# A change to a kernel

A Trainium2 kernel in raw Bass. Each change is traced through the code before it is run; then its result is given, and at the end why.

## The reference

~~~python
import numpy as np
import jax
import jax.numpy as jnp
def _softmax(x, axis=-1):
    return jax.nn.softmax(x, axis=axis)
def _gelu(x):
    return jax.nn.gelu(x, approximate=True)
def _silu(x):
    return jax.nn.silu(x)
def _sigmoid(x):
    return jax.nn.sigmoid(x)
def _layernorm(x, axis=-1, eps=1e-05):
    m = jnp.mean(x, axis=axis, keepdims=True)
    v = jnp.var(x, axis=axis, keepdims=True)
    return (x - m) / jnp.sqrt(v + eps)
def _scatter_add(tgt, idx, src, axis=0):
    return tgt.at[idx].add(src)
def _segment_sum(src, seg, n):
    return jax.ops.segment_sum(src, seg, n)
kernel_name = 'mk_seq_postln_d1_jaxref_r8_24fc2b'
def setup_inputs(seed: int=0):
    np.random.seed(seed)
    _w = jnp.asarray
    def _L0_attn_setup():
        import jax, jax.numpy as jnp
        import numpy as np
        D_MODEL = 128
        D_INNER = 256
        D_STATE = 16
        D_CONV = 4
        DT_RANK = 64
        BATCH = 2
        SEQ = 128
        def _silu(v):
            return v * jax.nn.sigmoid(v)
        key = jax.random.key(seed)
        ks = jax.random.split(key, 8)
        s = 0.02
        return {'x': jax.random.normal(ks[0], (BATCH, SEQ, D_MODEL), jnp.float32), 'norm_w': jnp.ones((D_MODEL,), jnp.float32), 'in_proj_w': jax.random.normal(ks[1], (2 * D_INNER, D_MODEL), jnp.float32) * s, 'conv_w': jax.random.normal(ks[2], (D_INNER, 1, D_CONV), jnp.float32) * s, 'conv_b': jnp.zeros((D_INNER,), jnp.float32), 'x_proj_w': jax.random.normal(ks[3], (DT_RANK + 2 * D_STATE, D_INNER), jnp.float32) * s, 'dt_proj_w': jax.random.normal(ks[4], (D_INNER, DT_RANK), jnp.float32) * s, 'dt_proj_b': jnp.zeros((D_INNER,), jnp.float32), 'A_log': jnp.log(jnp.broadcast_to(jnp.arange(1, D_STATE + 1, dtype=jnp.float32), (D_INNER, D_STATE))), 'D': jnp.ones((D_INNER,), jnp.float32), 'out_proj_w': jax.random.normal(ks[5], (D_MODEL, D_INNER), jnp.float32) * s}
    _L0_attn_in = _L0_attn_setup()
    def _L0_ffn_setup():
        import jax, jax.numpy as jnp
        import numpy as np
        DIM = 128
        HIDDEN = 384
        SCALE = 1.0 / 127.0
        def _dequant(w_int, dtype):
            return w_int.astype(dtype) * jnp.asarray(SCALE, dtype)
        key = jax.random.key(seed)
        k_x, k_g, k_u, k_d = jax.random.split(key, 4)
        x = jax.random.normal(k_x, (4, 256, DIM), dtype=jnp.float32)
        w_gate = jax.random.randint(k_g, (HIDDEN, DIM), -127, 128, dtype=jnp.int32)
        w_up = jax.random.randint(k_u, (HIDDEN, DIM), -127, 128, dtype=jnp.int32)
        w_down = jax.random.randint(k_d, (DIM, HIDDEN), -127, 128, dtype=jnp.int32)
        return {'x': x, 'w_gate': w_gate, 'w_up': w_up, 'w_down': w_down}
    _L0_ffn_in = _L0_ffn_setup()
    _d = {'L0_attn_x': _L0_attn_in['x'], 'L0_attn_norm_w': _L0_attn_in['norm_w'], 'L0_attn_in_proj_w': _L0_attn_in['in_proj_w'], 'L0_attn_conv_w': _L0_attn_in['conv_w'], 'L0_attn_conv_b': _L0_attn_in['conv_b'], 'L0_attn_x_proj_w': _L0_attn_in['x_proj_w'], 'L0_attn_dt_proj_w': _L0_attn_in['dt_proj_w'], 'L0_attn_dt_proj_b': _L0_attn_in['dt_proj_b'], 'L0_attn_A_log': _L0_attn_in['A_log'], 'L0_attn_D': _L0_attn_in['D'], 'L0_attn_out_proj_w': _L0_attn_in['out_proj_w'], 'L0_ffn_w_gate': _L0_ffn_in['w_gate'], 'L0_ffn_w_up': _L0_ffn_in['w_up'], 'L0_ffn_w_down': _L0_ffn_in['w_down']}
    _x0 = _d['L0_attn_x']
    _d['L0_attn_x'] = jax.random.normal(jax.random.fold_in(jax.random.key(seed), 1), (8, 512, 128), dtype=_x0.dtype)
    del _x0
    return _d
def reference(L0_attn_x, L0_attn_norm_w, L0_attn_in_proj_w, L0_attn_conv_w, L0_attn_conv_b, L0_attn_x_proj_w, L0_attn_dt_proj_w, L0_attn_dt_proj_b, L0_attn_A_log, L0_attn_D, L0_attn_out_proj_w, L0_ffn_w_gate, L0_ffn_w_up, L0_ffn_w_down):
    def _L0_attn_ref(x, norm_w, in_proj_w, conv_w, conv_b, x_proj_w, dt_proj_w, dt_proj_b, A_log, D, out_proj_w):
        import jax, jax.numpy as jnp
        import numpy as np
        D_MODEL = 128
        D_INNER = 256
        D_STATE = 16
        D_CONV = 4
        DT_RANK = 64
        BATCH = 2
        SEQ = 128
        def _silu(v):
            return v * jax.nn.sigmoid(v)
        b, l, d = x.shape
        x_copy = x
        h = x * jax.lax.rsqrt(jnp.mean(x * x, axis=-1, keepdims=True) + 1e-05) * norm_w
        x_and_res = h @ in_proj_w.T
        xs, res = jnp.split(x_and_res, 2, axis=-1)
        xc = jnp.transpose(xs, (0, 2, 1))
        xc = jax.lax.conv_general_dilated(xc, conv_w, window_strides=(1,), padding=[(D_CONV - 1, 0)], feature_group_count=D_INNER, dimension_numbers=('NCH', 'OIH', 'NCH'))
        xc = xc + conv_b[None, :, None]
        u = _silu(jnp.transpose(xc, (0, 2, 1)))
        A = -jnp.exp(A_log)
        x_dbl = u @ x_proj_w.T
        delta, Bm, Cm = jnp.split(x_dbl, [DT_RANK, DT_RANK + D_STATE], axis=-1)
        delta = jax.nn.softplus(delta @ dt_proj_w.T + dt_proj_b)
        deltaA = jnp.exp(jnp.einsum('bld,dn->bldn', delta, A))
        deltaB_u = (delta * u)[..., None] * Bm[:, :, None, :]
        def step(state, inp):
            dA, dBu, c = inp
            state = dA * state + dBu
            y = jnp.einsum('bdn,bn->bd', state, c)
            return (state, y)
        init = jnp.zeros((b, D_INNER, D_STATE), dtype=u.dtype)
        _, ys = jax.lax.scan(step, init, (jnp.transpose(deltaA, (1, 0, 2, 3)), jnp.transpose(deltaB_u, (1, 0, 2, 3)), jnp.transpose(Cm, (1, 0, 2))))
        y = jnp.transpose(ys, (1, 0, 2)) + u * D
        y = y * _silu(res)
        return y @ out_proj_w.T + x_copy
    def _L0_ffn_ref(x, w_gate, w_up, w_down):
        import jax, jax.numpy as jnp
        import numpy as np
        DIM = 128
        HIDDEN = 384
        SCALE = 1.0 / 127.0
        def _dequant(w_int, dtype):
            return w_int.astype(dtype) * jnp.asarray(SCALE, dtype)
        wg = _dequant(w_gate, x.dtype)
        wu = _dequant(w_up, x.dtype)
        wd = _dequant(w_down, x.dtype)
        gate = jnp.einsum('bsd,hd->bsh', x, wg)
        up = jnp.einsum('bsd,hd->bsh', x, wu)
        h = jax.nn.silu(gate) * up
        return jnp.einsum('bsh,dh->bsd', h, wd)
    x = L0_attn_x
    x = _layernorm(x + _L0_attn_ref(x, L0_attn_norm_w, L0_attn_in_proj_w, L0_attn_conv_w, L0_attn_conv_b, L0_attn_x_proj_w, L0_attn_dt_proj_w, L0_attn_dt_proj_b, L0_attn_A_log, L0_attn_D, L0_attn_out_proj_w), axis=-1)
    x = _layernorm(x + _L0_ffn_ref(x, L0_ffn_w_gate, L0_ffn_w_up, L0_ffn_w_down), axis=-1)
    return x
_drawn_inputs = setup_inputs
def setup_inputs(seed=0):
    import zlib
    import numpy as np
    out = dict(_drawn_inputs(seed))
    spreads = {'L0_attn_norm_w': (1.0, 0.6),
     'L0_attn_conv_b': (0.0, 0.8),
     'L0_attn_dt_proj_b': (0.0, 0.8),
     'L0_attn_D': (1.0, 0.6)}
    factors = {'L0_attn_in_proj_w': 8.0,
     'L0_attn_conv_w': 8.0,
     'L0_attn_x_proj_w': 8.0,
     'L0_attn_dt_proj_w': 8.0,
     'L0_attn_A_log': 8.0,
     'L0_attn_out_proj_w': 8.0}
    for name, (base, spread) in spreads.items():
        noise = np.random.default_rng([zlib.crc32(name.encode()), seed]).standard_normal(out[name].shape)
        drawn = base * np.exp(spread * noise) if base else spread * noise
        out[name] = jnp.asarray(drawn.astype(out[name].dtype))
    for name, factor in factors.items():
        out[name] = (out[name] * factor).astype(out[name].dtype)
    return out
~~~

## The kernel

This version passes the check below. Parts that the changes do not touch are left out, as marked.

~~~python
import concourse.bass as bass
from concourse import mybir
from contextlib import ExitStack
def mamba_swiglu_postln(nc, x, norm_w, in_w, conv_w, conv_b, xp_w, dt_w, dt_b, a_log, d_skip, out_w,
                        gate_w, up_w, down_w, out):
    f32, f32r, i32 = mybir.dt.float32, mybir.dt.float32r, mybir.dt.int32
    ALU, ACT, AX = mybir.AluOpType, mybir.ActivationFunctionType, mybir.AxisListType
    P = 128
    B, T, M = x.shape
    TILES = T // P
    DI = out_w.shape[1]
    HALVES = DI // P
    NS = a_log.shape[1]
    R = dt_w.shape[1]
    TAPS = conv_w.shape[2]
    NL = 4
    DB = P // NL
    BLOCKS = P // DB
    CHUNKS = NS // NL
    QUADS = HALVES * CHUNKS
    GROUPS = BLOCKS * QUADS
    HID = gate_w.shape[0] // P
    XB = R + NS
    XC = XB + NS
    WSCALE = 1.0 / 127.0
    SILU2 = WSCALE * WSCALE * WSCALE / 2
    EPS = 1e-5
    DECAYS = 3
    ctx = ExitStack()
    with ctx:
        def sb(name, shape, dt=f32):
            return ctx.enter_context(nc.sbuf_tensor(name, shape, dt))
        def pair(name, shape, dt=f32):
            return [sb(f"{name}{i}", shape, dt) for i in range(2)]
        def pb(name):
            return ctx.enter_context(nc.psum_tensor(name, [P, T], f32))
        def sem(name):
            return ctx.enter_context(nc.semaphore(name))
# ... lines 39 to 57 left out
        gather = sb("gather", [P, DB])
        spread = sb("spread", [P, BLOCKS, P])
        powm = sb("powm", [P, B * TILES])
        x_all = sb("x_all", [P, B * TILES, M])
        x_ss = sb("x_ss", [P, B * TILES])
        x_ms = sb("x_ms", [P, B * TILES])
        x_rs = sb("x_rs", [P, B * TILES])
# ... lines 65 to 68 left out
        xd = pair("xd", [XC, T])
# ... lines 70 to 74 left out
        y_out = pair("y_out", [P, TILES, M])
# ... lines 76 to 80 left out
        def room(buf):
            flat, at = buf.rearrange("p c t -> p (c t)"), [0]
            def cut(rows, cols, dt=f32):
                at[0] += cols
                assert at[0] <= BLOCKS * T
                return flat[0:rows, at[0] - cols:at[0]].bitcast(dt)
            return cut
# ... lines 88 to 101 left out
        r1 = sb("r1", [P, TILES, M])
        st1 = sb("st1", [P, TILES, 6])
        mv1 = sb("mv1", [P, TILES, 2])
        ve1 = sb("ve1", [P, TILES])
        nm1 = sb("nm1", [P, TILES])
        nmr1 = sb("nmr1", [P, TILES])
        rs1 = sb("rs1", [P, TILES])
        x1 = sb("x1", [P, TILES, M])
        x1_t = sb("x1_t", [M, T])
        g_th = sb("g_th", [P, 2, T])
        g_act = sb("g_act", [P, HID, T])
        st2 = sb("st2", [P, TILES, 6])
        mv2 = sb("mv2", [P, TILES, 2])
        ve2 = sb("ve2", [P, TILES])
        nm2 = sb("nm2", [P, TILES])
        nmr2 = sb("nmr2", [P, TILES])
        rs2 = sb("rs2", [P, TILES])
        decay_ps = [pb(f"decay_ps{i}") for i in range(DECAYS)]
# ... lines 120 to 131 left out
        consts0 = sem("consts0")
        ident_ready = sem("ident_ready")
        consts = sem("consts")
        pad_ready = sem("pad_ready")
        in_scaled = sem("in_scaled")
        wt_turned = sem("wt_turned")
        wt_taken = sem("wt_taken")
# ... lines 139 to 149 left out
        taken = [sem(f"taken{i}") for i in range(3)]
# ... lines 151 to 171 left out
        g_ready = sem("g_ready")
        ln1_step = sem("ln1_step")
        mv1_ready = sem("mv1_ready")
        ve1_ready = sem("ve1_ready")
        shift1_ready = sem("shift1_ready")
        rs1_ready = sem("rs1_ready")
        x1_ready = sem("x1_ready")
        r1_taken = sem("r1_taken")
        g_th_ready = sem("g_th_ready")
        ln2_step = sem("ln2_step")
        mv2_ready = sem("mv2_ready")
        ve2_ready = sem("ve2_ready")
        shift2_ready = sem("shift2_ready")
        rs2_ready = sem("rs2_ready")
        y_free = [sem(f"y_free{i}") for i in range(2)]
        PLAN = [["C", "S", "h", "xs0", "proj"],
                ["C", "S", "xs1", "res0"],
                ["C", "res1", "S", "xd"],
                ["C", "S", "z0", "z1", "x1"],
                ["C", "S", "gate0", "up0", "gate1", "up1", "gate2"],
                ["C", "S", "up2", "b0", "b1"],
                ["C", "S", "down", "b2", "b3"],
                ["C", "S"]]
        BANK = {"h": 0, "xs0": 1, "proj": 2, "xs1": 0, "res0": 2, "res1": 1, "xd": 0, "z0": 2, "z1": 1, "x1": 0,
                "gate0": 1, "up0": 2, "gate1": 0, "up1": 1, "gate2": 2, "up2": 0, "b0": 1, "b1": 2,
                "down": 0, "b2": 1, "b3": 2}
        ALL_JOBS = [name for quad in PLAN for name in quad if name in BANK]
        OUT_JOBS = [n for n in ALL_JOBS if n in ("proj", "x1", "down") or n[:-1] in ("gate", "up")]
        IN_JOBS = [n for n in ALL_JOBS if n not in OUT_JOBS]
        HEAD_JOBS = ["h", "xs0", "xs1", "res0", "xd", "res1", "z0", "z1", "b1", "b0", "b2", "b3"]
        def jobs_of(k):
            return HEAD_JOBS if k < 0 else IN_JOBS if k < 1 else OUT_JOBS if k > B - 2 else ALL_JOBS
        class Iteration:
            def __init__(self, k0, ahead=0):
                self.k0, self.ahead = k0, ahead
                self.scan = 0 <= k0 < B
                self.ins = k0 < B - 1
                self.outs = k0 > 0
                self.now, self.next = k0 % 2, (k0 + 1) % 2
                self.names = jobs_of(k0)
                earlier = [n for k in range(-1, k0) for n in jobs_of(k)]
                self.before = [sum(BANK[n] == b for n in earlier) for b in range(3)]
            def count(self, each, batch, n):
                return each * (self.k0 + batch) + n + each * self.ahead
            def wait(self, eng, s, each, batch, n):
                if each * (self.k0 + batch) + n > 0:
                    eng.wait_ge(s, self.count(each, batch, n))
            def job_count(self, name, less=0):
                mine = [n for n in self.names if BANK[n] == BANK[name]]
                at = self.before[BANK[name]] + mine.index(name) + 1 - less
                return at, at + sum(b == BANK[name] for b in BANK.values()) * self.ahead
            def wait_full(self, eng, name):
                eng.wait_ge(full[BANK[name]], self.job_count(name)[1])
            def wait_taken(self, eng, name):
                eng.wait_ge(taken[BANK[name]], self.job_count(name)[1])
            def wait_free(self, eng, name):
                at, value = self.job_count(name, 1)
                if at > 0:
                    eng.wait_ge(taken[BANK[name]], value)
            def ps(self, name):
                return dense_ps[BANK[name]]
            def take(self, ins, name):
                ins.then_inc(taken[BANK[name]], 1)
        def run(eng, iteration):
            for k in (-1, 0):
                iteration(Iteration(k))
            with eng.Fori(0, (B - 2) // 2) as i:
                for k in (1, 2):
                    iteration(Iteration(k, 2 * i))
            for k in (B - 1, B):
                iteration(Iteration(k))
        block = ctx.enter_context(nc.Block())
        @block.sync
        def _(sp):
            for s in y_free:
                sp.sem_inc(s, 16)
            xv = x.rearrange("b (i t) m -> t (b i) m", t=P)
            sp.dma_start(x_all[:, 0:TILES, :], xv[:, 0:TILES, :]).then_inc(ld_x0, 16)
            sp.dma_start(xp_raw[:, :], xp_w).then_inc(ld_xp, 16)
            sp.dma_start(dt_raw[:, :, :], dt_w.rearrange("(h d) r -> d h r", h=HALVES)).then_inc(ld_xp, 16)
            sp.dma_start(x_all[:, TILES:, :], xv[:, TILES:, :]).then_inc(ld_x, 16)
            sp.dma_start(gate_raw[:, :, :], gate_w.rearrange("(b h) m -> h b m", h=P)).then_inc(ld_ffn, 16)
            sp.dma_start(up_raw[:, :, :], up_w.rearrange("(b h) m -> h b m", h=P)).then_inc(ld_ffn, 16)
            sp.dma_start(down_raw[:, :], down_w).then_inc(ld_ffn, 16)
            y_rows = out.rearrange("b t m -> (b t) m")
            def replicate(dst, src, h, c, landed):
                rows = src[c * DB:(c + 1) * DB, h, :].unsqueeze(1).broadcast_to([DB, NL, T])
                sp.dma_start(dst[:, h, c, :], rows).then_inc(landed[h][c], 16)
            def iteration(it):
                def value(v):
                    return v if isinstance(v, int) else sp.snap(v)
                if it.ins:
                    halves = [value(it.count(HALVES, 1, h + 1)) for h in range(HALVES)]
                if it.outs:
                    done, row = value(it.job_count("down")[1]), value((it.k0 - 1 + it.ahead) * T)
                if it.ins:
                    if it.k0 == -1:
                        sp.wait_ge(du_ready, halves[0])
                        for c in range(BLOCKS):
                            replicate(du_rep, du, 0, c, du_in)
                    sp.wait_ge(delta_ready, halves[0])
                    for c in range(BLOCKS):
                        replicate(delta_rep, delta, 0, c, delta_in)
                    if it.k0 > -1:
                        sp.wait_ge(du_ready, halves[0])
                        for c in range(BLOCKS):
                            replicate(du_rep, du, 0, c, du_in)
                    sp.wait_ge(du_ready, halves[1])
                    for c in range(BLOCKS):
                        replicate(delta_rep, delta, 1, c, delta_in)
                    for c in range(BLOCKS):
                        replicate(du_rep, du, 1, c, du_in)
                if it.outs:
                    rows = y_rows[row:row + T, :] if isinstance(row, int) else y_rows[bass.ds(row, T), :]
                    sp.wait_ge(taken[BANK["down"]], done)
                    sp.dma_start(rows.rearrange("(i t) m -> t i m", t=P), y_out[it.next][:, :, :]
                                 ).then_inc(y_free[it.next], 16)
            run(sp, iteration)
            for s in y_free:
                sp.wait_ge(s, 16 + 16 * (B // 2))
        @block.tensor
        def _(pe):
# ... lines 294 to 325 left out
            def spread_delta(n):
                if n in (1, 2):
                    pe.wait_ge(wt_taken, 4 + n)
                if n >= DECAYS:
                    pe.wait_ge(scanned, n - DECAYS + 1)
                mm(decay_ps[n % DECAYS][:, :], spread[:, n, :], delta[:, 0, :], start=True, stop=True
                   ).then_inc(delta_spread, 1)
            def spread_c(it, quad):
                it.wait(pe, weighted_ready, QUADS, 0, quad)
                mm(c_ps[:, :], pick[:, CHUNKS + quad % CHUNKS, :], xd[it.now][:, :], start=True, stop=True
                   ).then_inc(c_ready, 1)
# ... lines 337 to 401 left out
            def iteration(it):
                if it.k0 == -1:
                    for name in it.names:
                        if name == "xs0":
                            early_weights()
                            pe.wait_ge(wt_taken, 1)
                        if name == "xs1":
                            pe.wait_ge(wt_taken, 2)
                        if name == "res0":
                            pe.wait_ge(wt_taken, 4)
                        if name == "b1":
                            late_weights()
                            pe.wait_ge(consts, 1)
                        if name == "b0":
                            pe.wait_ge(spread_made, 1)
                            pe.wait_ge(delta_ready, 1)
                            spread_delta(0)
                        job(it, name)
                        if name == "b0":
                            spread_delta(1)
                            spread_delta(2)
                    return
                if it.k0 == 0:
                    spread_delta(DECAYS)
                    pe.wait_ge(skip_ready, 1)
                    pe.wait_ge(wt_taken, 6)
                    pe.wait_ge(late_taken, 2)
                for quad, names in enumerate(PLAN):
                    for name in names:
                        if name == "C":
                            if it.scan:
                                spread_c(it, quad)
                        elif name == "S":
                            if quad > 0 and it.scan:
                                sum_states(it, quad - 1)
                            if quad == 0 and it.outs:
                                sum_states(it, QUADS - 1, -1)
                        elif name in it.names:
                            job(it, name)
            run(pe, iteration)
        @block.scalar
        def _(act):
            A = act.activation
# ... lines 445 to 454 left out
            def exp_decay(it, n):
# ... lines 456 to 463 left out
                col = (q * HALVES + h) * BLOCKS + c
                A(decay_ps[n % DECAYS][:, :], decay_ps[n % DECAYS][:, :] if spread_first else delta_rep[:, h, c, :],
                  ACT.Exp, scale=a_neg[:, col:col + 1]).then_inc(decay_ready, 1)
            def shift_scale(it, mv, mv_ready, ve, nm, ve_ready):
                it.wait(act, mv_ready, 1, -1, 1)
                A(ve[:, :], mv[:, :, 1], ACT.Copy, bias=EPS)
                A(nm[:, :], mv[:, :, 0], ACT.Copy, scale=-1.0).then_inc(ve_ready, 1)
            def normalise(it, dst, r, rs, nmr, shift_ready):
                it.wait(act, shift_ready, 1, -1, 1)
                for i in range(TILES):
                    last = A(dst[:, i, :], r(i), ACT.Identity, scale=rs[:, i:i + 1], bias=nmr[:, i:i + 1])
                return last
            def scale_x(it):
                for i in range(TILES):
                    at = (it.k0 + 1 + it.ahead) * TILES + i
                    xk = x_all[:, at, :] if isinstance(at, int) else x_all[:, bass.ds(at, 1), :]
                    rk = x_rs[:, at:at + 1] if isinstance(at, int) else x_rs[:, bass.ds(at, 1)]
                    last = A(hx[:, i, :], xk, ACT.Copy, scale=rk)
                last.then_inc(hx_ready, 1)
            def silu(it, name, dst, h):
                it.wait_full(act, f"{name}{h}")
                it.take(A(dst[it.next][:, h, :], it.ps(f"{name}{h}")[:, :], ACT.Silu,
                          bias=cb[:, h:h + 1] if name == "xs" else 0.0), f"{name}{h}")
            def z_parts(it, h):
                name = f"z{h}"
                it.wait_full(act, name)
                A(z_abs[:, h, :], it.ps(name)[:, :], ACT.Abs, bias=dtb[:, h:h + 1]).then_inc(z_step, 1)
                it.take(A(z_pos[:, h, :], it.ps(name)[:, :], ACT.Relu, bias=dtb[:, h:h + 1]), name)
            def take_b(it, q):
                it.wait_full(act, f"b{q}")
                it.take(A(b_rep[it.next][:, q, :], it.ps(f"b{q}")[:, :], ACT.Copy), f"b{q}")
            def dense(it, step):
                if it.ins:
# ... lines 497 to 510 left out
                        it.take(A(xd[it.next][:, :], it.ps("xd")[0:XC, :], ACT.Copy), "xd")
# ... lines 512 to 519 left out
                    if step == 18:
                        it.wait(act, z_step, 4, 1, 3)
                        A(z_w[:, :, :], z_e[:, :, :], ACT.Copy, bias=1.0).then_inc(z_step, 1)
                    if step == 19:
                        it.wait(act, prod_ready, QUADS, 0, CHUNKS + 1)
                        it.wait(act, z_step, 4, 1, 4)
                        A(z_wm[:, :, :], z_w[:, :, :], ACT.Copy, bias=-1.0).then_inc(wm_ready, 1)
                    if step == 23:
                        it.wait(act, z_step, 4, 1, 3)
                        A(z_ln[:, :, :], z_e[:, :, :], ACT.Ln, bias=1.0).then_inc(ln_ready, 1)
                    for q, at in enumerate((24, 25, 27, 28)):
                        if step == at:
                            take_b(it, q)
                if it.outs:
                    if step == 7:
                        it.wait_full(act, "proj")
                        it.take(A(r1[:, :, :], it.ps("proj")[:, :].rearrange("p (i m) -> p i m", m=M), ACT.Copy), "proj")
                    if step == 10:
                        shift_scale(it, mv1, mv1_ready, ve1, nm1, ve1_ready)
                    if step == 12:
                        normalise(it, x1, lambda i: r1[:, i, :], rs1, nmr1, shift1_ready).then_inc(x1_ready, 1)
                    if step == 16:
                        it.wait_full(act, "x1")
                        it.take(A(x1_t[:, :], it.ps("x1")[:, :], ACT.Copy), "x1")
                    for b, at in enumerate((19, 20, 21)):
                        if step == at:
                            it.wait_full(act, f"gate{b}")
                            A(g_th[:, b % 2, :], it.ps(f"gate{b}")[:, :], ACT.Tanh, scale=WSCALE / 2
                              ).then_inc(g_th_ready, 1)
                    if step == 29:
                        shift_scale(it, mv2, mv2_ready, ve2, nm2, ve2_ready)
                    if step == 31:
                        act.wait_ge(y_free[it.next], 16 + 16 * ((it.k0 - 1) // 2) + 8 * it.ahead)
                        ps = it.ps("down")
                        it.take(normalise(it, y_out[it.next], lambda i: ps[:, i * P:(i + 1) * P], rs2, nmr2,
                                          shift2_ready), "down")
            def head(it):
                act.wait_ge(rs_ready, 1)
                scale_x(it)
                act.wait_ge(ld_nw, 16)
                it.wait_full(act, "h")
                it.take(A(h_t[:, TAPS - 1:], it.ps("h")[:, :], ACT.Copy, scale=nw[:, 0:1]), "h")
                act.wait_ge(ld_vec, 16 * 3)
                silu(it, "xs", u, 0)
                silu(it, "xs", u, 1)
                silu(it, "res", sres, 0)
                it.wait_full(act, "xd")
                it.take(A(xd[it.next][:, :], it.ps("xd")[0:XC, :], ACT.Copy), "xd")
                silu(it, "res", sres, 1)
                for h in range(HALVES):
                    it.wait_full(act, f"z{h}")
                    A(z_abs[:, h, :], it.ps(f"z{h}")[:, :], ACT.Abs, bias=dtb[:, h:h + 1]).then_inc(z_step, 1)
                    act.wait_ge(z_step, 2 * h + 1)
                    A(z_e[:, h, :], z_abs[:, h, :], ACT.Exp, scale=-1.0).then_inc(z_step, 1)
                    if h == 0:
                        act.wait_ge(wt_turned, 5)
                        A(a_exp[:, :], y_ps[:, 0:CHUNKS * HALVES * BLOCKS], ACT.Exp).then_inc(a_exped, 1)
                    act.wait_ge(z_step, 2 * h + 2)
                    A(z_ln[:, h, :], z_e[:, h, :], ACT.Ln, bias=1.0).then_inc((ln0_ready, ln_ready)[h], 1)
                act.wait_ge(a_ready, 1)
            def late_copies():
                act.wait_ge(wt_turned, 8)
                A(gate_t[:, :, :].rearrange("p b h -> p (b h)"), c_ps[:, 0:HID * P], ACT.Copy).then_inc(late_taken, 1)
                A(out_t[:, :, :].rearrange("p h m -> p (h m)"), y_ps[:, P:(1 + HALVES) * P], ACT.Copy
                  ).then_inc(late_taken, 1)
                for q in (2, 3):
                    take_b(Iteration(-1), q)
            def iteration(it):
                if it.k0 == -1:
                    head(it)
                    return
                if it.scan:
                    exp_decay(it, 0)
                for n in range(GROUPS):
                    if it.scan and n + 1 < GROUPS:
                        exp_decay(it, n + 1)
                    if it.k0 == 0 and n == 1:
                        late_copies()
                    dense(it, n)
            run(act, iteration)
        @block.gpsimd
        def _(pool):
            TT = pool.tensor_tensor
            pool.memset(ident[:], 0.0).then_inc(consts0, 1)
            pool.memset(powm[:, :], -0.5).then_inc(consts0, 1)
            pool.memset(gather[:, :], 1.0).then_inc(consts0, 1)
            pool.memset(pick[:, :, :], 0.0).then_inc(consts0, 1)
            sel = pool.affine_select
            pool.wait_ge(consts0, 4)
            sel(out=ident[:, :], in_=ident[:, :], compare_op=ALU.not_equal, fill=1.0, base=0,
                pattern=[[-1, P]], channel_multiplier=1).then_inc(ident_ready, 1)
# ... lines 611 to 623 left out
            def late_setup():
                pool.wait_ge(ld_ffn, 48)
                pool.tensor_copy(gate_f[:], gate_raw[:]).then_inc(ffn_float, 1)
                pool.tensor_copy(up_f[:], up_raw[:]).then_inc(ffn_float, 1)
                pool.tensor_copy(down_f[:], down_raw[:]).then_inc(ffn_float, 1)
                pool.wait_ge(ms_ready, 2)
                TT(x_rs[:, TILES:], x_ms[:, TILES:], powm[:, TILES:], ALU.pow).then_inc(rs_ready, 1)
            def multiply(it, quad):
                h, q = quad // CHUNKS, quad % CHUNKS
                it.wait(pool, scanned, GROUPS, 0, BLOCKS * (quad - 1))
                if q == 0:
                    for c in range(BLOCKS):
                        it.wait(pool, du_in[h][c], 16, 0, 16)
                if quad == 0:
                    prev = Iteration(it.k0 - 1, it.ahead)
                    prev.wait_taken(pool, "b2")
                    prev.wait_taken(pool, "b3")
                b = b_rep[it.now][:, q, :].unsqueeze(1).broadcast_to([P, BLOCKS, T])
                TT(prod[quad % 2][:, :, :], du_rep[:, h, :, :], b, ALU.mult).then_inc(prod_ready, 1)
            def error(it, h):
                it.wait(pool, wm_ready, 1, 1, 1)
                TT(z_wm[:, h, :], z_e[:, h, :], z_wm[:, h, :], ALU.subtract).then_inc(soft_step, 1)
            def soften(it, h):
                it.wait(pool, ln_ready, 1, 1, 1)
                TT(z_ln[:, h, :], z_ln[:, h, :], z_pos[:, h, :], ALU.add).then_inc(soft_step, 1)
                it.wait(pool, soft_step, 4, 1, 3 + h)
                TT(delta[:, h, :], z_ln[:, h, :], z_wm[:, h, :], ALU.add).then_inc(delta_ready, 1)
            def scale_u(it, h):
                it.wait(pool, delta_ready, HALVES, 1, h + 1)
                if h == HALVES - 1:
                    it.wait(pool, decay_ready, GROUPS, 0, GROUPS)
                TT(du[:, h, :], delta[:, h, :], u[it.next][:, h, :], ALU.mult).then_inc(du_ready, 1)
            def scale_shift(it, ve, nm, ve_ready, rs, nmr, rs_ready_, shift_ready):
                it.wait(pool, ve_ready, 1, -1, 1)
                TT(rs[:, :], ve[:, :], powm[:, 0:TILES], ALU.pow).then_inc(rs_ready_, 1)
                it.wait(pool, rs_ready_, 1, -1, 1)
                TT(nmr[:, :], nm[:, :], rs[:, :], ALU.mult).then_inc(shift_ready, 1)
            def iteration(it):
                if it.k0 == -1:
                    late_setup()
                    error(it, 1)
                    it.wait_taken(pool, "b0")
                    for c in (2, 3):
                        pool.wait_ge(du_in[0][c], 16)
                        TT(prod[0][:, c, :], du_rep[:, 0, c, :], b_rep[0][:, 0, :], ALU.mult
                           ).then_inc(third_ready if c == 2 else prod_ready, 1)
                    return
                for quad in range(1, QUADS):
                    if it.scan:
                        if it.k0 == 0 and quad == 1:
                            pool.wait_ge(first_ready, 2)
                            for c in (0, 1):
                                pool.wait_ge(du_in[0][c], 16)
                        if it.k0 == 0 and quad < CHUNKS:
                            Iteration(-1).wait_taken(pool, f"b{quad}")
                        multiply(it, quad)
                        if it.k0 == 0 and quad == 2:
                            soften(Iteration(-1), 1)
                            scale_u(Iteration(-1), 1)
                    if it.outs and quad == 3:
                        scale_shift(it, ve1, nm1, ve1_ready, rs1, nmr1, rs1_ready, shift1_ready)
                    if it.ins and quad == 5:
                        error(it, 0)
                        error(it, 1)
                    if it.ins and quad == 6:
                        soften(it, 0)
                        scale_u(it, 0)
                    if it.ins and quad == 7:
                        soften(it, 1)
                if it.outs:
                    scale_shift(it, ve2, nm2, ve2_ready, rs2, nmr2, rs2_ready, shift2_ready)
                if it.ins:
                    multiply(Iteration(it.k0 + 1, it.ahead), 0)
                    scale_u(it, 1)
            run(pool, iteration)
        @block.vector
        def _(dve):
            TT, TS, STT = dve.tensor_tensor, dve.tensor_scalar, dve.scalar_tensor_tensor
            def mean_square(n, lo, hi):
                flat = x_all[:, lo:hi, :].rearrange("p t m -> p (t m)")
                TT(x_sq[:, lo * M:hi * M], flat, flat, ALU.mult).then_inc(ms_step, 1)
                dve.wait_ge(ms_step, 2 * n - 1)
                dve.tensor_reduce(out=x_ss[:, lo:hi], in_=x_sq[:, lo * M:hi * M].rearrange("p (t m) -> p t m", m=M),
                                  op=ALU.add, axis=AX.X).then_inc(ms_step, 1)
                dve.wait_ge(ms_step, 2 * n)
                TS(x_ms[:, lo:hi], x_ss[:, lo:hi], 1.0 / M, EPS, ALU.mult, ALU.add).then_inc(ms_ready, 1)
# ... lines 710 to 729 left out
            def late_setup():
                dve.wait_ge(ld_vec, 16 * 3)
                dve.wait_ge(ident_ready, 1)
                for h in range(HALVES):
                    last = TS(skip_t[:, h, :], ident[:, :], dsk[:, h:h + 1], None, ALU.mult)
                TS(twice[:, :], ident[:, :], 2.0, None, ALU.mult).then_inc(skip_ready, 1)
                dve.wait_ge(ld_out, 32)
                dve.tensor_copy(al_q[:, :, :].rearrange("b q (d n) -> b q d n", n=NL),
                                al_raw[:, :].rearrange("b (d q n) -> b q d n", q=CHUNKS, n=NL)).then_inc(al_sorted, 1)
                dve.wait_ge(ld_x, 16)
                mean_square(2, TILES, B * TILES)
            def relu_z(it, h):
                dve.wait_ge(z_step, 2 * h + 1)
                it.wait_full(dve, f"z{h}")
                it.take(TS(z_pos[:, h, :], it.ps(f"z{h}")[:, :], dtb[:, h:h + 1], 0.0, ALU.add, ALU.max), f"z{h}")
            def take_b(it, q):
                it.wait_full(dve, f"b{q}")
                it.take(dve.tensor_copy(b_rep[0][:, q, :], it.ps(f"b{q}")[:, :]), f"b{q}")
# ... lines 748 to 773 left out
            def multiply_first(it, c):
                if c == 0:
                    it.wait_taken(dve, "b0")
                dve.wait_ge(du_in[0][c], 16)
                TT(prod[0][:, c, :], du_rep[:, 0, c, :], b_rep[0][:, 0, :], ALU.mult).then_inc(first_ready, 1)
                dve.wait_ge(first_ready, c + 1)
# ... lines 780 to 792 left out
            def weigh(it, quad, batch=0):
                it.wait(dve, scanned, GROUPS, batch, BLOCKS * (quad + 1))
                it.wait(dve, summed, QUADS, batch, quad - 1)
                it.wait(dve, c_ready, QUADS, batch, quad + 1)
                TT(weighted[quad % 2][:, :, :], state[quad % 2][:, :, :],
                   c_ps[:, :].unsqueeze(1).broadcast_to([P, BLOCKS, T]), ALU.mult).then_inc(weighted_ready, 1)
            def combine(it, h, batch):
                side = it.now if batch == 0 else it.next
                it.wait(dve, summed, QUADS, batch, CHUNKS * (h + 1))
                TT(g[:, h, :], y_ps[:, :], sres[side][:, h, :], ALU.mult).then_inc(g_ready, 1)
            def dense(it, step):
                if it.outs:
                    if step == 3:
                        combine(it, 1, -1)
                    if step == 7:
                        it.wait_taken(dve, "proj")
                        for i in range(TILES):
                            last = dve.bn_stats(st1[:, i, :], r1[:, i, :])
                        last.then_inc(ln1_step, 1)
                    if step == 8:
                        for i in range(TILES):
                            last = dve.bn_aggr(mv1[:, i, :], st1[:, i, :])
                        last.then_inc(mv1_ready, 1)
                if it.scan and step == 19:
                    combine(it, 0, 0)
                if it.outs:
                    for b, (at, then) in enumerate(((20, 21), (21, 22), (23, 24))):
                        if step == then:
                            it.wait_full(dve, f"up{b}")
                            it.wait_taken(dve, f"gate{b}")
                            it.take(TT(g_act[:, b, :], g_act[:, b, :], it.ps(f"up{b}")[:, :], ALU.mult), f"up{b}")
                    for b, (at, then) in enumerate(((20, 21), (21, 22), (23, 24))):
                        if step == at:
                            it.wait(dve, g_th_ready, HID, -1, b + 1)
                            it.take(STT(out=g_act[:, b, :], in0=g_th[:, b % 2, :], scalar=1.0,
                                        in1=it.ps(f"gate{b}")[:, :], op0=ALU.add, op1=ALU.mult), f"gate{b}")
                    if step == 27:
                        it.wait_full(dve, "down")
                        for i in range(TILES):
                            last = dve.bn_stats(st2[:, i, :], it.ps("down")[:, i * P:(i + 1) * P])
                        last.then_inc(ln2_step, 1)
                    if step == 28:
                        for i in range(TILES):
                            last = dve.bn_aggr(mv2[:, i, :], st2[:, i, :])
                        last.then_inc(mv2_ready, 1)
            def iteration(it):
                if it.k0 == -1:
                    late_setup()
                    soften_first(it)
                    return
                for n in range(GROUPS):
                    if it.scan:
                        scan(it, n)
                    if it.outs and n in (8, 28):
                        it.wait(dve, ln1_step if n == 8 else ln2_step, 1, -1, 1)
                    if it.scan:
                        if n % BLOCKS == 0 and n > 0:
                            weigh(it, n // BLOCKS - 1)
                        elif n == 0 and it.outs:
                            weigh(it, QUADS - 1, -1)
                    dense(it, n)
                if it.k0 == B - 1:
                    weigh(it, QUADS - 1)
            run(dve, iteration)
_NAMES = ["x", "norm_w", "in_proj_w", "conv_w", "conv_b", "x_proj_w", "dt_proj_w", "dt_proj_b", "A_log", "D",
          "out_proj_w"]
_INS = ["L0_attn_" + n for n in _NAMES] + ["L0_ffn_w_gate", "L0_ffn_w_up", "L0_ffn_w_down"]
def kernel(**inputs):
# ... lines 861 to 865 left out
    for name in _INS:
        a = np.ascontiguousarray(inputs[name])
        arrays[name + "_in"] = a
        args.append(nc.dram_tensor(name + "_in", a.shape, mybir.dt.from_np(a.dtype), kind="ExternalInput").ap())
    shape = np.shape(inputs["L0_attn_x"])
    out = nc.dram_tensor("out_dram", shape, mybir.dt.float32, kind="ExternalOutput").ap()
# ... lines 872 to 875 left out
~~~

## The check

Each version is built for the chip and then run in the instruction-level simulator with its race detector on. The run must end, and the outputs must be finite and agree with the reference within bounds. A version can fail by a data race, a semaphore race, a deadlock, NaN or inf, wrong values, a read of memory that it has not written, or a refusal by the build. The simulator fills memory that was never written with NaN and refuses most reads of bytes that still belong to an earlier tile.

## Change 1, to the kernel above

~~~diff
--- before.py
+++ after.py
@@ -102,8 +102,6 @@
         r1 = sb("r1", [P, TILES, M])
         st1 = sb("st1", [P, TILES, 6])
         mv1 = sb("mv1", [P, TILES, 2])
-        ve1 = sb("ve1", [P, TILES])
-        nm1 = sb("nm1", [P, TILES])
         nmr1 = sb("nmr1", [P, TILES])
         rs1 = sb("rs1", [P, TILES])
         x1 = sb("x1", [P, TILES, M])
@@ -112,8 +110,6 @@
         g_act = sb("g_act", [P, HID, T])
         st2 = sb("st2", [P, TILES, 6])
         mv2 = sb("mv2", [P, TILES, 2])
-        ve2 = sb("ve2", [P, TILES])
-        nm2 = sb("nm2", [P, TILES])
         nmr2 = sb("nmr2", [P, TILES])
         rs2 = sb("rs2", [P, TILES])
         decay_ps = [pb(f"decay_ps{i}") for i in range(DECAYS)]
@@ -172,7 +168,6 @@
         g_ready = sem("g_ready")
         ln1_step = sem("ln1_step")
         mv1_ready = sem("mv1_ready")
-        ve1_ready = sem("ve1_ready")
         shift1_ready = sem("shift1_ready")
         rs1_ready = sem("rs1_ready")
         x1_ready = sem("x1_ready")
@@ -180,16 +175,17 @@
         g_th_ready = sem("g_th_ready")
         ln2_step = sem("ln2_step")
         mv2_ready = sem("mv2_ready")
-        ve2_ready = sem("ve2_ready")
         shift2_ready = sem("shift2_ready")
+        y_raw = sem("y_raw")
+        y_ready = sem("y_ready")
         rs2_ready = sem("rs2_ready")
         y_free = [sem(f"y_free{i}") for i in range(2)]
-        PLAN = [["C", "S", "h", "xs0", "proj"],
-                ["C", "S", "xs1", "res0"],
-                ["C", "res1", "S", "xd"],
-                ["C", "S", "z0", "z1", "x1"],
-                ["C", "S", "gate0", "up0", "gate1", "up1", "gate2"],
-                ["C", "S", "up2", "b0", "b1"],
+        PLAN = [["h", "C", "S", "xs0"],
+                ["proj", "C", "S", "xs1"],
+                ["res0", "C", "S", "res1", "xd"],
+                ["z0", "z1", "x1", "C", "S"],
+                ["C", "S", "gate0", "up0", "gate1", "up1"],
+                ["gate2", "up2", "C", "S", "b0", "b1"],
                 ["C", "S", "down", "b2", "b3"],
                 ["C", "S"]]
         BANK = {"h": 0, "xs0": 1, "proj": 2, "xs1": 0, "res0": 2, "res1": 1, "xd": 0, "z0": 2, "z1": 1, "x1": 0,
@@ -207,6 +203,7 @@
                 self.scan = 0 <= k0 < B
                 self.ins = k0 < B - 1
                 self.outs = k0 > 0
+                self.done = k0 > 1
                 self.now, self.next = k0 % 2, (k0 + 1) % 2
                 self.names = jobs_of(k0)
                 earlier = [n for k in range(-1, k0) for n in jobs_of(k)]
@@ -233,10 +230,10 @@
             def take(self, ins, name):
                 ins.then_inc(taken[BANK[name]], 1)
         def run(eng, iteration):
-            for k in (-1, 0):
+            for k in (-1, 0, 1, 2):
                 iteration(Iteration(k))
-            with eng.Fori(0, (B - 2) // 2) as i:
-                for k in (1, 2):
+            with eng.Fori(0, (B - 4) // 2) as i:
+                for k in (3, 4):
                     iteration(Iteration(k, 2 * i))
             for k in (B - 1, B):
                 iteration(Iteration(k))
@@ -262,8 +259,13 @@
                     return v if isinstance(v, int) else sp.snap(v)
                 if it.ins:
                     halves = [value(it.count(HALVES, 1, h + 1)) for h in range(HALVES)]
-                if it.outs:
-                    done, row = value(it.job_count("down")[1]), value((it.k0 - 1 + it.ahead) * T)
+                if it.done:
+                    done, row = value(it.count(1, -2, 1)), value((it.k0 - 2 + it.ahead) * T)
+                if it.done:
+                    rows = y_rows[row:row + T, :] if isinstance(row, int) else y_rows[bass.ds(row, T), :]
+                    sp.wait_ge(y_ready, done)
+                    sp.dma_start(rows.rearrange("(i t) m -> t i m", t=P), y_out[it.now][:, :, :]
+                                 ).then_inc(y_free[it.now], 16)
                 if it.ins:
                     if it.k0 == -1:
                         sp.wait_ge(du_ready, halves[0])
@@ -281,12 +283,10 @@
                         replicate(delta_rep, delta, 1, c, delta_in)
                     for c in range(BLOCKS):
                         replicate(du_rep, du, 1, c, du_in)
-                if it.outs:
-                    rows = y_rows[row:row + T, :] if isinstance(row, int) else y_rows[bass.ds(row, T), :]
-                    sp.wait_ge(taken[BANK["down"]], done)
-                    sp.dma_start(rows.rearrange("(i t) m -> t i m", t=P), y_out[it.next][:, :, :]
-                                 ).then_inc(y_free[it.next], 16)
             run(sp, iteration)
+            sp.wait_ge(y_ready, B)
+            sp.dma_start(y_rows[(B - 1) * T:, :].rearrange("(i t) m -> t i m", t=P), y_out[(B - 1) % 2][:, :, :]
+                         ).then_inc(y_free[(B - 1) % 2], 16)
             for s in y_free:
                 sp.wait_ge(s, 16 + 16 * (B // 2))
         @block.tensor
@@ -464,14 +464,10 @@
                 col = (q * HALVES + h) * BLOCKS + c
                 A(decay_ps[n % DECAYS][:, :], decay_ps[n % DECAYS][:, :] if spread_first else delta_rep[:, h, c, :],
                   ACT.Exp, scale=a_neg[:, col:col + 1]).then_inc(decay_ready, 1)
-            def shift_scale(it, mv, mv_ready, ve, nm, ve_ready):
-                it.wait(act, mv_ready, 1, -1, 1)
-                A(ve[:, :], mv[:, :, 1], ACT.Copy, bias=EPS)
-                A(nm[:, :], mv[:, :, 0], ACT.Copy, scale=-1.0).then_inc(ve_ready, 1)
-            def normalise(it, dst, r, rs, nmr, shift_ready):
-                it.wait(act, shift_ready, 1, -1, 1)
+            def normalise(it, batch, dst, src, rs, nmr, shift_ready):
+                it.wait(act, shift_ready, 1, batch, 1)
                 for i in range(TILES):
-                    last = A(dst[:, i, :], r(i), ACT.Identity, scale=rs[:, i:i + 1], bias=nmr[:, i:i + 1])
+                    last = A(dst[:, i, :], src[:, i, :], ACT.Identity, scale=rs[:, i:i + 1], bias=nmr[:, i:i + 1])
                 return last
             def scale_x(it):
                 for i in range(TILES):
@@ -524,7 +520,7 @@
                         it.wait(act, prod_ready, QUADS, 0, CHUNKS + 1)
                         it.wait(act, z_step, 4, 1, 4)
                         A(z_wm[:, :, :], z_w[:, :, :], ACT.Copy, bias=-1.0).then_inc(wm_ready, 1)
-                    if step == 23:
+                    if step == 19:
                         it.wait(act, z_step, 4, 1, 3)
                         A(z_ln[:, :, :], z_e[:, :, :], ACT.Ln, bias=1.0).then_inc(ln_ready, 1)
                     for q, at in enumerate((24, 25, 27, 28)):
@@ -534,10 +530,8 @@
                     if step == 7:
                         it.wait_full(act, "proj")
                         it.take(A(r1[:, :, :], it.ps("proj")[:, :].rearrange("p (i m) -> p i m", m=M), ACT.Copy), "proj")
-                    if step == 10:
-                        shift_scale(it, mv1, mv1_ready, ve1, nm1, ve1_ready)
                     if step == 12:
-                        normalise(it, x1, lambda i: r1[:, i, :], rs1, nmr1, shift1_ready).then_inc(x1_ready, 1)
+                        normalise(it, -1, x1, r1, rs1, nmr1, shift1_ready).then_inc(x1_ready, 1)
                     if step == 16:
                         it.wait_full(act, "x1")
                         it.take(A(x1_t[:, :], it.ps("x1")[:, :], ACT.Copy), "x1")
@@ -546,13 +540,13 @@
                             it.wait_full(act, f"gate{b}")
                             A(g_th[:, b % 2, :], it.ps(f"gate{b}")[:, :], ACT.Tanh, scale=WSCALE / 2
                               ).then_inc(g_th_ready, 1)
-                    if step == 29:
-                        shift_scale(it, mv2, mv2_ready, ve2, nm2, ve2_ready)
-                    if step == 31:
+                    if step == 26:
                         act.wait_ge(y_free[it.next], 16 + 16 * ((it.k0 - 1) // 2) + 8 * it.ahead)
-                        ps = it.ps("down")
-                        it.take(normalise(it, y_out[it.next], lambda i: ps[:, i * P:(i + 1) * P], rs2, nmr2,
-                                          shift2_ready), "down")
+                        it.wait_full(act, "down")
+                        it.take(A(y_out[it.next][:, :, :], it.ps("down")[:, :].rearrange("p (i m) -> p i m", m=M),
+                                  ACT.Copy), "down")
+                if it.done and step == 1:
+                    normalise(it, -2, y_out[it.now], y_out[it.now], rs2, nmr2, shift2_ready).then_inc(y_ready, 1)
             def head(it):
                 act.wait_ge(rs_ready, 1)
                 scale_x(it)
@@ -597,6 +591,8 @@
                         late_copies()
                     dense(it, n)
             run(act, iteration)
+            normalise(Iteration(B + 1), -2, y_out[(B - 1) % 2], y_out[(B - 1) % 2], rs2, nmr2, shift2_ready
+                      ).then_inc(y_ready, 1)
         @block.gpsimd
         def _(pool):
             TT = pool.tensor_tensor
@@ -653,11 +649,6 @@
                 if h == HALVES - 1:
                     it.wait(pool, decay_ready, GROUPS, 0, GROUPS)
                 TT(du[:, h, :], delta[:, h, :], u[it.next][:, h, :], ALU.mult).then_inc(du_ready, 1)
-            def scale_shift(it, ve, nm, ve_ready, rs, nmr, rs_ready_, shift_ready):
-                it.wait(pool, ve_ready, 1, -1, 1)
-                TT(rs[:, :], ve[:, :], powm[:, 0:TILES], ALU.pow).then_inc(rs_ready_, 1)
-                it.wait(pool, rs_ready_, 1, -1, 1)
-                TT(nmr[:, :], nm[:, :], rs[:, :], ALU.mult).then_inc(shift_ready, 1)
             def iteration(it):
                 if it.k0 == -1:
                     late_setup()
@@ -680,8 +671,6 @@
                         if it.k0 == 0 and quad == 2:
                             soften(Iteration(-1), 1)
                             scale_u(Iteration(-1), 1)
-                    if it.outs and quad == 3:
-                        scale_shift(it, ve1, nm1, ve1_ready, rs1, nmr1, rs1_ready, shift1_ready)
                     if it.ins and quad == 5:
                         error(it, 0)
                         error(it, 1)
@@ -690,8 +679,6 @@
                         scale_u(it, 0)
                     if it.ins and quad == 7:
                         soften(it, 1)
-                if it.outs:
-                    scale_shift(it, ve2, nm2, ve2_ready, rs2, nmr2, rs2_ready, shift2_ready)
                 if it.ins:
                     multiply(Iteration(it.k0 + 1, it.ahead), 0)
                     scale_u(it, 1)
@@ -800,6 +787,17 @@
                 side = it.now if batch == 0 else it.next
                 it.wait(dve, summed, QUADS, batch, CHUNKS * (h + 1))
                 TT(g[:, h, :], y_ps[:, :], sres[side][:, h, :], ALU.mult).then_inc(g_ready, 1)
+            def aggregate(mv, st, mv_ready):
+                for i in range(TILES):
+                    last = dve.bn_aggr(mv[:, i, :], st[:, i, :])
+                last.then_inc(mv_ready, 1)
+            def scale(it, mv, mv_ready, rs, rs_ready_):
+                it.wait(dve, mv_ready, 1, -1, 1)
+                TS(rs[:, :], mv[:, :, 1], EPS, -0.5, ALU.add, ALU.mult).then_inc(rs_ready_, 1)
+            def shift(it, mv, rs, rs_ready_, nmr, shift_ready):
+                it.wait(dve, rs_ready_, 1, -1, 1)
+                STT(out=nmr[:, :], in0=mv[:, :, 0], scalar=-1.0, in1=rs[:, :], op0=ALU.mult, op1=ALU.mult
+                    ).then_inc(shift_ready, 1)
             def dense(it, step):
                 if it.outs:
                     if step == 3:
@@ -810,9 +808,11 @@
                             last = dve.bn_stats(st1[:, i, :], r1[:, i, :])
                         last.then_inc(ln1_step, 1)
                     if step == 8:
-                        for i in range(TILES):
-                            last = dve.bn_aggr(mv1[:, i, :], st1[:, i, :])
-                        last.then_inc(mv1_ready, 1)
+                        aggregate(mv1, st1, mv1_ready)
+                    if step == 9:
+                        scale(it, mv1, mv1_ready, rs1, rs1_ready)
+                    if step == 10:
+                        shift(it, mv1, rs1, rs1_ready, nmr1, shift1_ready)
                 if it.scan and step == 19:
                     combine(it, 0, 0)
                 if it.outs:
@@ -827,14 +827,16 @@
                             it.take(STT(out=g_act[:, b, :], in0=g_th[:, b % 2, :], scalar=1.0,
                                         in1=it.ps(f"gate{b}")[:, :], op0=ALU.add, op1=ALU.mult), f"gate{b}")
                     if step == 27:
-                        it.wait_full(dve, "down")
+                        it.wait_taken(dve, "down")
                         for i in range(TILES):
-                            last = dve.bn_stats(st2[:, i, :], it.ps("down")[:, i * P:(i + 1) * P])
+                            last = dve.bn_stats(st2[:, i, :], y_out[it.next][:, i, :])
                         last.then_inc(ln2_step, 1)
                     if step == 28:
-                        for i in range(TILES):
-                            last = dve.bn_aggr(mv2[:, i, :], st2[:, i, :])
-                        last.then_inc(mv2_ready, 1)
+                        aggregate(mv2, st2, mv2_ready)
+                    if step == 29:
+                        scale(it, mv2, mv2_ready, rs2, rs2_ready)
+                    if step == 30:
+                        shift(it, mv2, rs2, rs2_ready, nmr2, shift2_ready)
             def iteration(it):
                 if it.k0 == -1:
                     late_setup()
~~~

### Trace

1. The hunks, in diff order.
 - `ve1`, `nm1`, `ve2`, `nm2` and the semaphores `ve1_ready`, `ve2_ready` are removed; `y_raw` and `y_ready` are added.
 - `PLAN` moves jobs across "C" and "S" on TensorE.
 - `self.done = k0 > 1` is added; `run` peels k=1 and 2, and loops over k=3, 4.
 - SP: the store of `y_out` moves to the next iteration, to buffer `it.now`, with a final store after `run`.
 - ScalarE: `shift_scale` is gone, `normalise` takes a batch and a source, the Ln into `z_ln` moves from step 23 to 19, bank `down` is copied into `y_out` at step 26, and `y_out` is normalised in place at step 1 of the next iteration and once after `run`.
 - Pool: `scale_shift` and its two calls are gone.
 - VectorE: `aggregate`, `scale` and `shift` are added at steps 8, 9, 10 and 28, 29, 30; `bn_stats` for `st2` reads `y_out`.

2. Names. The users of `ve*` and `nm*` were `shift_scale` and `scale_shift`, both deleted together with their waits. `y_raw` has no printed user. `powm` is still read by `late_setup` for `x_rs`.

3. Loop split, with B = 8. Python handles k=-1, 0, 1, 2. `Fori(0, 2)` gives 3, 4 and then 5, 6. Then 7 and 8 follow. `jobs_of` gives `ALL_JOBS` for k=1 to 6, so the slope per `ahead` in `job_count` is right for all looped trips. For k=7, `earlier` counts -1 to 6 directly. This closes.

4. Does the new `PLAN` change the order of jobs in a bank? Flattened, it reads h, xs0, proj, xs1, res0, res1, xd, z0, z1, x1, gate0, up0, gate1, up1, gate2, up2, b0, b1, down, b2, b3. The old one gives the same list, so every `full` and `taken` count keeps its value.

5. Can a job now placed before "C" block a wait that it depends on?
 - proj stands before C1. It needs both halves of g; `combine(it, 1, -1)` at VectorE step 3 needs the S of the last quad, which is in quad 0, earlier. C1 is needed only by `weigh(1)` at n=8, and VectorE step 7 waits for proj taken by ScalarE step 7. No cycle.
 - x1 stands before C3. It needs `x1_ready` from ScalarE step 12, which needs VectorE step 10; C3 is first needed at n=16.
 - gate2 (bank 2) needs up0 taken at VectorE step 21. up2 (bank 0) needs gate1 taken, also at 21. C5 is first needed at n=24. `weigh(4)` at n=20 uses C4, issued before the gates.
 - down follows C6, which needs `weigh(5)` at n=24, and up2 is taken at VectorE step 24. ScalarE takes down at 26, before b2 and b3 at 27 and 28.
 The waits inside `job`, `sum_states` and the first steps of ScalarE's `dense` are left out, so h before C0 cannot be fully closed here; nothing printed makes a cycle.

6. Store counts. `normalise` at iteration k waits `shift2_ready` for (k-2)+1 = k-1; VectorE has added one per iteration from k=1, so at k=2 the value 1 comes from k=1 step 30. `y_ready` grows at k=2 to 8, seven times, and once after `run`, giving 8. SP waits for k-1: 1 at k=2, 2 at k=3, 7 at k=8, then `B`. Each wait is met.

7. Buffers. At k=1 ScalarE writes `y_out[0]`; at k=2 `it.now` is 0, the same buffer. At k=3 the write to buffer 0 waits `y_free[0]` for 16 + 16·1 = 32, which is the initial 16 plus the store from SP's k=2. In the loop, `8 * it.ahead` with ahead=2 adds 16 per trip. The last trip writes batch 7 in buffer 1 at k=8. The final waits of 80 equal 16 + 4·16 for each buffer. Only one store per buffer is in flight, so the completion count cannot be mixed.

8. Does in-place normalising race with `bn_stats`? Stats wait on `taken` of down, then the n=28 wait on `ln2_step` precedes `bn_aggr`, `scale` waits `mv2_ready`, `shift` waits `rs2_ready`, and ScalarE waits `shift2_ready`. The chain covers the read. The Trainium skill's Vector engine page says the DRAIN does not make a same-engine read-after-write safe, and each of these reads has its semaphore wait.

9. Overwrite of `rs2` and `nmr2` at k step 29 and 30, while ScalarE reads them at k step 1? VectorE step 27 waits on `taken` from ScalarE step 26, which lies behind step 1 on that strict FIFO engine. For `rs1` and `nmr1`, step 12 of iteration k is followed by the take of proj at step 7 of k+1, which VectorE step 7 waits for. Closed by `it.wait_taken(dve, "proj")`.

10. Ln at step 19 overwrites `z_ln`. Pool's last reader, through `delta` on the same bytes, is `scale_u(it, 1)` at the end of the previous iteration, or at quad 2 for k=0. The preceding block at step 19 waits `prod_ready` for `CHUNKS + 1` = 5, the multiply of quad 4, later on Pool than either. It also needs `z_step` 3, implied by the 4 just waited. No race found.

11. Operands. `TS(rs, mv[:, :, 1], EPS, -0.5, ...)` is SBUF to SBUF with two fp32 immediates; `STT` has both inputs in SBUF at partition 0. `down` is one PSUM bank read by ScalarE into SBUF. All have legal placements.

12. What does `scale` compute? The removed Pool code had `TT(rs[:, :], ve[:, :], powm[:, 0:TILES], ALU.pow)`, with `powm` set to -0.5 and ve = var + EPS, so rs = (var+EPS)^(-1/2). The new line is `TS(rs[:, :], mv[:, :, 1], EPS, -0.5, ALU.add, ALU.mult)`. By the form of `TS(x_ms, x_ss, 1.0 / M, EPS, ALU.mult, ALU.add)`, this yields (var + EPS)·(-0.5). For var = 4 the old value is 0.5 and the new one is -2.0.

13. Does anything downstream repair it? `shift` gives nmr = -mean·rs, and `normalise` gives rs·r + nmr = rs·(r - mean). So x1 is -(var+EPS)/2·(r - mean), wrong in sign and size. The second layer norm uses the same `scale`, so the output is again the centred row times minus half its variance.

14. Does it overflow first? With r1 of deviation about 5, x1 is near 60. The FFN, with weights near 0.58 over 128 and 384 terms, gives roughly 500·60² ≈ 2e6. Half its cube is near 4e18, below the fp32 limit of 3e38. x1 would have to be near 1e5 to overflow, a row deviation near 60. The values stay finite, by this estimate.

15. Weighing. Counts, buffers and orders hold on the printed lines; the unseen waits around h leave a small doubt about a deadlock. The `ALU.mult` in `scale` is met on every schedule and reaches every output element. The forecast is finite output far from the reference.

Verdict before the run: it gives wrong values (chance of passing: 2 in 100).

### Result

The version produced NaN or inf.

~~~text
NonfiniteError: st2 has 4 nonfinite elements, 0.5208333333333333%
~~~

## Trying a fix

Step 12 found it: `scale` ends in `ALU.mult`. The message's 4 elements are 0.5208% of 768, one `bn_stats` output of 128 by 6. Step 14 bounded values, not the squares `bn_stats` sums, which come earlier for the same batch and overflowed here, likely in extreme rows. The power restores the removed Pool arithmetic.

~~~diff
--- before.py
+++ after.py
@@ -794,5 +794,5 @@
             def scale(it, mv, mv_ready, rs, rs_ready_):
                 it.wait(dve, mv_ready, 1, -1, 1)
-                TS(rs[:, :], mv[:, :, 1], EPS, -0.5, ALU.add, ALU.mult).then_inc(rs_ready_, 1)
+                TS(rs[:, :], mv[:, :, 1], EPS, -0.5, ALU.add, ALU.pow).then_inc(rs_ready_, 1)
             def shift(it, mv, rs, rs_ready_, nmr, shift_ready):
                 it.wait(dve, rs_ready_, 1, -1, 1)
~~~

Both layer norms share `scale`, so one operator gives (var + EPS) to the power -0.5 for `rs1` and `rs2`, keeps `x1` near unit size and removes the overflow. No wait, count or buffer changes. The remaining risks are a refusal of `ALU.pow` as the second operation of a VectorE `tensor_scalar`, which no printed line uses, and an ordering fault around the left-out waits that the early stop hid. Both look small. Chance of passing: 91 in 100.

The patched version was refused by the build.

~~~text
DOES NOT COMPILE: (TensorScalarPtr: I-3096)Source Kernel "kernel:"File "kernel.py",line 796 [INTERNAL_ERROR] [NCC_IXCG864] ISA check failed
 6# 0x0000561B900E859B in bin/walrus_driver
[cut]
~~~

### A second try, on top of the first

The first try named the right arithmetic fault, but its patch fell short: the build refuses the instruction carrying it. NCC_IXCG864 says that an ISA check failed on a TensorScalarPtr at line 796, and the patch altered only the `TS` in `scale`, from `ALU.mult` to `ALU.pow`; its `ALU.mult` form had built. VectorE therefore cannot raise to the power in this form. The kernel has a form that the check accepted, Pool's `TT` with `powm` and `ALU.pow`, still used for `x_rs`. The repair lets VectorE add EPS into `rs`, Pool raise it in place, and VectorE do `shift`. `rs1_ready` and `rs2_ready` now gain two per iteration: VectorE's sum, awaited by Pool at 2(k-1)+1, and Pool's power, awaited by `shift` at 2k. ScalarE's deferred `normalise` and the merged waits stay.

~~~diff
--- before.py
+++ after.py
@@ -650,4 +650,7 @@
                     it.wait(pool, decay_ready, GROUPS, 0, GROUPS)
                 TT(du[:, h, :], delta[:, h, :], u[it.next][:, h, :], ALU.mult).then_inc(du_ready, 1)
+            def root(it, rs, rs_ready_):
+                it.wait(pool, rs_ready_, 2, -1, 1)
+                TT(rs[:, :], rs[:, :], powm[:, 0:TILES], ALU.pow).then_inc(rs_ready_, 1)
             def iteration(it):
                 if it.k0 == -1:
@@ -672,4 +675,6 @@
                             soften(Iteration(-1), 1)
                             scale_u(Iteration(-1), 1)
+                    if it.outs and quad == 3:
+                        root(it, rs1, rs1_ready)
                     if it.ins and quad == 5:
                         error(it, 0)
@@ -680,4 +685,6 @@
                     if it.ins and quad == 7:
                         soften(it, 1)
+                if it.outs:
+                    root(it, rs2, rs2_ready)
                 if it.ins:
                     multiply(Iteration(it.k0 + 1, it.ahead), 0)
@@ -794,7 +801,7 @@
             def scale(it, mv, mv_ready, rs, rs_ready_):
                 it.wait(dve, mv_ready, 1, -1, 1)
-                TS(rs[:, :], mv[:, :, 1], EPS, -0.5, ALU.add, ALU.pow).then_inc(rs_ready_, 1)
+                TS(rs[:, :], mv[:, :, 1], EPS, None, ALU.add).then_inc(rs_ready_, 1)
             def shift(it, mv, rs, rs_ready_, nmr, shift_ready):
-                it.wait(dve, rs_ready_, 1, -1, 1)
+                it.wait(dve, rs_ready_, 2, -1, 2)
                 STT(out=nmr[:, :], in0=mv[:, :, 0], scalar=-1.0, in1=rs[:, :], op0=ALU.mult, op1=ALU.mult
                     ).then_inc(shift_ready, 1)
~~~

Every instruction form is one the kernel already uses. Pool reaches the first root after the quad 3 multiply, which needs 8 scans, before VectorE waits at step 10; it reaches the second after quad 7, which needs 24, before step 30. Neither makes a cycle. Increments of each shared semaphore alternate under waits, so none can be miscounted. The left-out waits around the reordered `PLAN` and a race the early stops hid remain the main risks. Chance of passing: 86 in 100.

The patched version passed the check.

The patch cures the fault: the pass confirms the inverse square root in both layer norms and the two-count waits together, untimed and not run on a chip. It gives up one part of the change, since the inverse root again needs Pool between `scale` and `shift`, and Pool's next quad 0 multiply waits behind `root`. "Every instruction form is one the kernel already uses" claims more than the printed lines show: no printed `TS` pairs one immediate with `ALU.add` alone, though `twice` has the same form with `ALU.mult`. `y_raw` stays unused.

## Why change 1 failed

The rule comes from the reference's `_layernorm`, which divides by the root of var + EPS: the factor has to be a power of -0.5, never a product with it. Before the change, Pool's `TT` with `powm` and `ALU.pow` supplied it for both norms. A chip would be harmed: the same instruction computes a wrong factor, whether or not it overflows (not run).

The trace in hindsight. Steps 12 and 13 hold. Step 14 went wrong by ruling out overflow: "With r1 of deviation about 5, x1 is near 60." The deviation was assumed, not derived. `setup_inputs` multiplies six weight inputs by 8.0 and draws `norm_w` and `D` with a log-normal spread of 0.6, so outlier rows deserved a bound.

The step also tested only the final cube in `normalise`. It did not visit `bn_stats(st2[:, i, :], y_out[it.next][:, i, :])`, which comes earlier for the same batch. By the step's own factor of 500, squares near 3e38 need `x1` near 2e8 and a row deviation of some 700. A few extreme rows suffice. Its own lower threshold, a deviation near 60, already left little room against a guess of 5, so step 15 should not have called the output finite. The printed inputs and the sixth-power growth would have shown the risk; the exact size needs the inputs computed.

Step 11 checked the placements of the operands and not whether VectorE takes the operation that the line needed. The first try showed the difference: with `ALU.pow` in place of `ALU.mult` the same line was refused by the build, so one changed word was not a repair. The patched version sends the power to Pool, where `x_rs` already has it.

To carry over. When a changed normalisation turns a power into a product, bound the growth for outlier rows through every later product and squared statistic, from the scaled inputs, before choosing between wrong values and overflow. When repairing it, put the power in an instruction form and on an engine that the build is known to accept.
